# A change to a kernel

A Trainium2 kernel in raw Bass. Each change is traced through the code before it is run; then its result is given, and at the end why.

## The inputs

From the reference program:

~~~python
kernel_name = 'mk_seq_postln_d1_jaxref_r8_d5901f'
_drawn_inputs = setup_inputs
def setup_inputs(seed: int=0):
    np.random.seed(seed)
    _w = jnp.asarray
    def _L0_attn_setup():
        import jax, jax.numpy as jnp
        import numpy as np
        import math
        B, T, C = (2, 256, 256)
        NH, L = (16, 128)
        key = jax.random.key(seed)
        ks = jax.random.split(key, 7)
        s = 0.02
        return {'x': jax.random.normal(ks[0], (B, T, C), dtype=jnp.float32), 'W_lat': jax.random.normal(ks[1], (C, L), dtype=jnp.float32) * s, 'b_lat': jnp.zeros((L,), dtype=jnp.float32), 'W_d': jax.random.normal(ks[2], (C, NH * L), dtype=jnp.float32) * s, 'b_d': jnp.zeros((NH * L,), dtype=jnp.float32), 'W_proj': jax.random.normal(ks[3], (NH * L, C), dtype=jnp.float32) * s, 'b_proj': jnp.zeros((C,), dtype=jnp.float32)}
    _L0_attn_in = _L0_attn_setup()
    def _L0_ffn_setup():
        import jax, jax.numpy as jnp
        import numpy as np
        B, S, D, DFF = (4, 512, 256, 1024)
        CAPACITY_FACTOR = 0.5
        K = int(CAPACITY_FACTOR * S)
        key = jax.random.key(seed)
        ks = jax.random.split(key, 5)
        hidden_states = jax.random.normal(ks[0], (B, S, D), dtype=jnp.float32)
        router_weight = jax.random.normal(ks[1], (D,), dtype=jnp.float32) * 0.02
        router_bias = jnp.zeros((1,), dtype=jnp.float32)
        w1 = jax.random.normal(ks[2], (D, DFF), dtype=jnp.float32) * (1.0 / np.sqrt(D))
        b1 = jnp.zeros((DFF,), dtype=jnp.float32)
        w2 = jax.random.normal(ks[3], (DFF, D), dtype=jnp.float32) * (1.0 / np.sqrt(DFF))
        b2 = jnp.zeros((D,), dtype=jnp.float32)
        return {'hidden_states': hidden_states, 'router_weight': router_weight, 'router_bias': router_bias, 'w1': w1, 'b1': b1, 'w2': w2, 'b2': b2}
    _L0_ffn_in = _L0_ffn_setup()
    _d = {'L0_attn_x': _L0_attn_in['x'], 'L0_attn_W_lat': _L0_attn_in['W_lat'], 'L0_attn_b_lat': _L0_attn_in['b_lat'], 'L0_attn_W_d': _L0_attn_in['W_d'], 'L0_attn_b_d': _L0_attn_in['b_d'], 'L0_attn_W_proj': _L0_attn_in['W_proj'], 'L0_attn_b_proj': _L0_attn_in['b_proj'], 'L0_ffn_router_weight': _L0_ffn_in['router_weight'], 'L0_ffn_router_bias': _L0_ffn_in['router_bias'], 'L0_ffn_w1': _L0_ffn_in['w1'], 'L0_ffn_b1': _L0_ffn_in['b1'], 'L0_ffn_w2': _L0_ffn_in['w2'], 'L0_ffn_b2': _L0_ffn_in['b2']}
    _x0 = _d['L0_attn_x']
    _d['L0_attn_x'] = jax.random.normal(jax.random.fold_in(jax.random.key(seed), 1), (2, 512, 256), dtype=_x0.dtype)
    del _x0
    return _d
def setup_inputs(seed=0):
    import zlib
    import numpy as np
    out = dict(_drawn_inputs(seed))
    spreads = {'L0_attn_b_lat': (0.0, 0.1),
     'L0_attn_b_d': (0.0, 2.0),
     'L0_attn_b_proj': (0.0, 0.1),
     'L0_ffn_b1': (0.0, 0.596),
     'L0_ffn_b2': (0.0, 0.411)}
    factors = {'L0_attn_W_d': 6.639}
    for name, (base, spread) in spreads.items():
        noise = np.random.default_rng([zlib.crc32(name.encode()), seed]).standard_normal(out[name].shape)
        drawn = base * np.exp(spread * noise) if base else spread * noise
        out[name] = jnp.asarray(drawn.astype(out[name].dtype))
    for name, factor in factors.items():
        out[name] = (out[name] * factor).astype(out[name].dtype)
    return out
~~~

## The kernel

This version passes the check below. Parts that the changes do not touch are left out, as marked.

~~~python
import math
from contextlib import ExitStack
import concourse.bass as bass
from concourse import mybir
F32 = mybir.dt.float32
F32R = mybir.dt.float32r
U32 = mybir.dt.uint32
BF16 = mybir.dt.bfloat16
ACT = mybir.ActivationFunctionType
ALU = mybir.AluOpType
P = 128
BATCH, SEQ, DIM = 2, 512, 256
HEADS, LAT = 16, 128
FFN = 1024
KEEP = SEQ // 2
TILES = SEQ // P
CH = DIM // P
FCH = FFN // P
RCH = KEEP // P
# ... lines 20 to 23 left out
P_OFF = [P * (j * (j + 1) // 2) for j in range(TILES)]
# ... lines 25 to 27 left out
def mk_layer_kernel(nc, x, W_lat, b_lat, W_d, b_d, W_proj, b_proj, router_w, router_b,
                    w1, b1, w2, b2, out):
    with ExitStack() as top:
        def sb(name, shape, dt=F32, stack=top):
            return stack.enter_context(nc.sbuf_tensor(name, shape, dt))
# ... lines 33 to 46 left out
        ident = sb("ident", [P, P])
        ident_r = sb("ident_r", [P, P], F32R)
# ... lines 49 to 53 left out
        B_LAT, B_ONE, BIASES = HEADS, HEADS + 1, HEADS + 1 + FCH
        bias_rows = sb("bias_rows", [BIASES, P])
        bias_cols = sb("bias_cols", [P, BIASES])
# ... lines 57 to 71 left out
        squared = sb("squared", [P, TILES, DIM])
        dots = sb("dots", [P, BATCH, TILES])
        score = sb("score", [P, BATCH, TILES])
        score_row = sb("score_row", [P, SEQ])
        beats = sb("beats", [P, TILES, SEQ], BF16)
# ... lines 77 to 81 left out
        half_tanh = sb("half_tanh", [P, BATCH, TILES])
        x1_hi = sb("x1_hi", [P, TILES, DIM], F32R)
        x1_lo = sb("x1_lo", [P, TILES, DIM], F32R)
        sel = sb("sel", [P, TILES, KEEP], F32R)
        bank = [top.enter_context(nc.psum_tensor(f"bank{i}", [P, 512], F32)) for i in range(6)]
        ps_s3, ps_s2, ps_s10, ps_t0, ps_t1, ps_y = bank
        ps_q = ps_s3
        ps_out = top.enter_context(nc.psum_tensor("ps_out", [P, TILES, DIM], F32))
        def sems(name):
            return [sem(f"{name}{b}") for b in range(BATCH)]
        x_in = [[sem(f"x_in{b}_{half}") for half in range(2)] for b in range(BATCH)]
        wd_in, wp_in = sems("wd_in"), sems("wp_in")
        wlat_in, bias_in, rows_in, w1_in, w2_in = (sem(n) for n in ("wlat_in", "bias_in", "rows_in", "w1_in", "w2_in"))
        still_filled, filled, ident_done, ident_r_done, consts = (
            sem(n) for n in ("still_filled", "filled", "ident_done", "ident_r_done", "consts"))
        bias_turned, bias_done = sem("bias_turned"), sem("bias_done")
        wlat_hi_done, wlat_split = sem("wlat_hi_done"), sem("wlat_split")
        x_turned, x_hi_done, x_split, x1_started = sem("x_turned"), sem("x_hi_done"), sem("x_split"), sem("x1_started")
        kT_ready, kT_done, kT_hi_done, kT_split = (
            sem(n) for n in ("kT_ready", "kT_done", "kT_hi_done", "kT_split"))
        k_turned, k_last_done, k_hi_done, k_split = (
            sem(n) for n in ("k_turned", "k_last_done", "k_hi_done", "k_split"))
        wd_hi_done, wd_split = sem("wd_hi_done"), sem("wd_split")
        wp_hi_done, wp_split = sem("wp_hi_done"), sem("wp_split")
        wf_hi_done, wf_split = sem("wf_hi_done"), sem("wf_split")
        q_ready, q_first_done, q_hi_done, q_lo_done = (
            sem(n) for n in ("q_ready", "q_first_done", "q_hi_done", "q_lo_done"))
        mask_done = sem("mask_done")
        scores_ready, negmax_done, exp_done, rinv_done = (
            sem(n) for n in ("scores_ready", "negmax_done", "exp_done", "rinv_done"))
# ... lines 112 to 134 left out
            sem(n) for n in ("minus_mean_done", "squares_done", "last_var_done"))
        sum_done, stored, routed = sems("sum_done"), sems("stored"), sems("routed")
        def wait(eng, s, value):
# ... lines 138 to 149 stand in the diff
        k_lo = [sb(f"k_lo{b}", [P, TILES - 1, LAT], F32R, att) for b in range(BATCH)]
        k_last = [sb(f"k_last{b}", [P, LAT], F32, att) for b in range(BATCH)]
        wd_raw = [sb(f"wd_raw{s}", [P, CH, LAT], F32, att) for s in range(2)]
        wd_hi = [sb(f"wd_hi{s}", [P, CH, LAT], F32R, att) for s in range(2)]
        wd_lo = [sb(f"wd_lo{s}", [P, CH, LAT], F32R, att) for s in range(2)]
        wp_raw = [sb(f"wp_raw{s}", [P, DIM], F32, att) for s in range(2)]
        wp_hi = [sb(f"wp_hi{s}", [P, DIM], F32R, att) for s in range(2)]
        wp_lo = [sb(f"wp_lo{s}", [P, DIM], F32R, att) for s in range(2)]
        qT_first = [sb(f"qT_first{s}", [P, P], F32, att) for s in range(2)]
        qT_hi = [sb(f"qT_hi{s}", [P, SEQ], F32R, att) for s in range(2)]
        qT_lo = [sb(f"qT_lo{s}", [P, SEQ], F32R, att) for s in range(2)]
        yT_hi, yT_lo = sb("yT_hi", [P, SEQ], F32R, att), sb("yT_lo", [P, SEQ], F32R, att)
        last_yT_hi, last_yT_lo = sb("last_yT_hi", [P, SEQ], F32R, att), sb("last_yT_lo", [P, SEQ], F32R, att)
        words = ExitStack()
        probs = [sb(f"probs{s}", [P, P_COLS], F32, words) for s in range(2)]
        words.close()
        prob_words = [sb(f"prob_words{s}", [P, P_COLS], F32R, att) for s in range(2)]
# ... lines 167 to 177 left out
        score_bank = {3: ps_s3[:, :], 2: ps_s2[:, 0:3 * P], 1: ps_s10[:, 2 * P:4 * P], 0: ps_s10[:, 0:P]}
        turns = [([0], ps_t0, ps_t0[:, :], slice(PT_OFF[0], PT_OFF[0] + 4 * P)),
                 ([1], ps_t1, ps_t1[:, 0:3 * P], slice(PT_OFF[1], PT_OFF[1] + 3 * P)),
                 ([3, 2], ps_t0, ps_t0[:, P:3 * P], slice(PT_OFF[2], PT_OFF[2] + 2 * P))]
        def yT_of(at):
            return (last_yT_hi, last_yT_lo) if at.fixed == UNITS + 1 else (yT_hi, yT_lo)
        class Period:
            def __init__(self, p, fixed, turn):
                self.p, self.fixed, self.turn = p, fixed, turn
            def live(self, k):
                return 0 <= self.fixed + k < UNITS
            def batch(self, k):
                return (self.fixed + k) // HEADS
            def place(self, k):
                return (self.fixed + k) % 2
            def use(self, k):
                return self.turn + (self.fixed + k) // 2
            def head(self, k):
# ... lines 196 to 201 stand in the diff
                for q in range(p, first):
                    body(Period(q, q, 0))
                if times:
                    with eng.Fori(0, times) as i:
# ... lines 206 to 212 stand in the diff
         AT_PUSH, AT_REST, AT_REST_2, AT_PICKED) = range(AT_OUT + 1, AT_OUT + 14)
        WF_PERIODS = range(13, 29)
        WF_PART = WF_COLS // len(WF_PERIODS)
        def x1_of(b):
            return x1[:, b * TILES:(b + 1) * TILES, :]
        hidden_banks = [[ps_s10[:, 0:KEEP], ps_s2[:, 0:KEEP], ps_s3[:, 0:KEEP]],
                        [ps_out[:, 0, :], ps_out[:, 2, :], ps_s2[:, 0:KEEP], ps_s3[:, 0:KEEP]]]
        def hidden_bank(b, f):
            return hidden_banks[b][f % len(hidden_banks[b])]
        def net_bank(b, r):
            return ((ps_y, ps_s10), (ps_t0, ps_t1))[b][r][:, 0:DIM]
        def chosen_bank(c):
            return (ps_s3, ps_s2)[c][:, 0:KEEP]
# ... lines 226 to 229 left out
        ps_kT = ps_out[:, 0:2, :].rearrange("p a d -> p (a d)")
        ps_k = ps_out[:, 2:4, :].rearrange("p a d -> p (a d)")
        block = top.enter_context(nc.Block())
        @block.sync
        def _(sp):
            wd = W_d.rearrange("(c p) n -> p c n", p=P)
            def load_wd(unit, place, head):
                wait(sp, wd_split, unit - 1)
                sp.dma_start(wd_raw[place][:], wd[:, :, bass.ds(head * LAT, LAT)]).then_inc(wd_in[place], 16)
            def load_wp(unit, place, head):
                wait(sp, wp_split, unit - 1)
                sp.dma_start(wp_raw[place][:], W_proj[bass.ds(head * LAT, LAT), :]).then_inc(wp_in[place], 16)
# ... lines 242 to 246 left out
            sp.dma_start(wlat_raw[:], W_lat.rearrange("(c p) l -> p c l", p=P)).then_inc(wlat_in, 16)
            load_wd(0, 0, 0)
            sp.dma_start(bias_rows[0:HEADS, :], b_d.rearrange("(h l) -> h l", l=LAT)).then_inc(bias_in, 16)
            sp.dma_start(bias_rows[B_LAT:B_LAT + 1, :], b_lat.rearrange("(a l) -> a l", a=1)).then_inc(bias_in, 16)
            sp.dma_start(bias_rows[B_ONE:B_ONE + FCH, :], b1.rearrange("(f l) -> f l", l=P)).then_inc(bias_in, 16)
# ... lines 252 to 254 left out
            for dst, src in ((bproj_all, b_proj), (b2_all, b2), (rw_all, router_w), (rb_all, router_b)):
                n = src.shape[0]
                sp.dma_start(dst[:], src.rearrange("(a n) -> a n", a=1).broadcast_to([P, n])).then_inc(rows_in, 16)
# ... lines 258 to 287 left out
        def _(pe):
            def product(dst, left, right, first=True, last=True, check=False):
                (lh, ll), (rh, rl) = left, right
                pe.matmul(dst, lh, rh, start=first, stop=False, skip_group_check=check)
                pe.matmul(dst, lh, rl, start=False, stop=False, skip_group_check=check)
                return pe.matmul(dst, ll, rh, start=False, stop=last, skip_group_check=check)
            def turn_x(b):
                for half in range(2):
                    pe.wait_ge(x_in[b][half], 16)
                    for c in range(CH):
                        dst = (ps_t0, ps_t1)[c]
# ... lines 299 to 349 stand in the diff
                    if j == 3:
                        wait(pe, q_lo_done, p + 1)
                    if j:
                        wait(pe, negmax_done, p * 4 - {3: 3, 2: 2, 1: 0}[j])
                    t = slice(j * P, (j + 1) * P)
                    if j:
                        last = product(dst, (qT_hi[s][:, t], qT_lo[s][:, t]), (kT_hi[b][:, 0:n], kT_lo[b][:, 0:n]))
                    else:
                        wait(pe, q_first_done, p + 1)
                        last = pe.matmul(dst, qT_first[s][:, :], kT[b][:, 0:P], start=True, stop=True)
                    if j != 1:
                        last.then_inc(scores_ready, 1)
            def turn(at, n):
                p, s = at.p, at.place(-1)
                tiles, dst, _, _ = turns[n]
                if n == 0:
                    wait(pe, norm_act, p)
                    wait(pe, norm_dve, p * 3)
                wait(pe, pt_lo_done, p * 3 - (3, 4, 2)[n])
                if n == 1 and at.fixed - 1 in (AT_TURN, AT_RANK):
# ... lines 370 to 377 stand in the diff
                        last = pe.transpose(dst[:, a:a + P].bitcast(F32R), prob_words[s][:, P_OFF[j] + i * P:P_OFF[j] + (i + 1) * P], ident_r[:, :])
                        a += P
                last.then_inc(pt_ready, 1)
            def queries(at):
                b, s = at.batch(1), at.place(1)
                wait(pe, wd_split, at.p + 2)
                wait(pe, negmax_done, at.p * 4 + 1)
                for c in range(CH):
                    last = product(ps_q[:, :], (wd_hi[s][:, c, :], wd_lo[s][:, c, :]),
                                   (xT_hi[b][:, c, :], xT_lo[b][:, c, :]), c == 0, c == CH - 1)
                last.then_inc(q_ready, 1)
            def project(at):
                b, s = at.batch(-2), at.place(-2)
                y_hi, y_lo = yT_of(at)
                head = at.fixed - 2 - b * HEADS
                wait(pe, wp_split, at.p - 1)
                wait(pe, y_lo_done, at.p - 1)
                if head == 0:
                    if b == 0:
                        pe.wait_ge(k_split, BATCH)
                        pe.wait_ge(kT_done, BATCH)
                        pe.wait_ge(kT_split, BATCH)
                for j in range(TILES):
# ... lines 401 to 403 left out
                    last = product(ps_out[:, j, :], (y_hi[:, t], y_lo[:, t]), (wp_hi[s][:, :], wp_lo[s][:, :]),
                                   b == 0 and head == 0 and j % 2 == 0, head == HEADS - 1, True)
                    if j == 1 and at.fixed == LAST - 1:
                        last.then_inc(proj_half, 1)
                last.then_inc(proj_done, 1)
            def values(at):
# ... lines 410 to 414 left out
                if at.fixed == AT_PICKED:
                    pe.wait_ge(xs_split[0], CH)
# ... lines 417 to 423 left out
                pe.matmul(ps_y[:, SEQ - P:], k_last[b][:, :], pT_last[:, :], start=False, stop=True).then_inc(y_ready, 1)
            def turn_scores(b, dst):
                pe.wait_ge(score_done[b], 1)
                for j in range(TILES):
                    last = pe.transpose(dst[:, j * P:(j + 1) * P], score[:, b, j:j + 1].to_broadcast([P, P]), ident[:, :])
                last.then_inc(score_turned[b], 1)
            def rank_cols(b, dst):
                pe.wait_ge(compared[b], TILES)
                for j in range(TILES):
                    for i in range(j + 1):
                        last = pe.matmul(dst[:, j:j + 1], beats[:, i, j * P:(j + 1) * P], ones_bf[:, 0:1],
                                         start=(i == 0), stop=(i == j))
                last.then_inc(rank_ready[b], 1)
            def turn_picked():
                pe.wait_ge(picked_in[0], 16)
                pe.wait_ge(y_lo_done, AT_PICKED - 1)
                for c in range(CH):
                    for r in range(RCH):
                        last = pe.transpose(ps_y[:, c * KEEP + r * P:c * KEEP + (r + 1) * P].bitcast(F32R),
                                            picked[:, 0, r, c * P:(c + 1) * P], ident_r[:, :])
                last.then_inc(gathered[0], 1)
            def gather():
                pe.wait_ge(gelu_done[0], FCH)
                for j in range(TILES):
                    pe.wait_ge(x1_split[j // 2], 1)
                    pe.wait_ge(sel_done, j + 1)
                    for c in range(CH):
                        cs = slice(c * P, (c + 1) * P)
                        pe.matmul(chosen_bank(c), x1_hi[:, j, cs], sel[:, j, :], start=(j == 0), stop=False,
                                  skip_group_check=True)
                        last = pe.matmul(chosen_bank(c), x1_lo[:, j, cs], sel[:, j, :], start=False,
                                         stop=(j == TILES - 1), skip_group_check=True)
                        if j == TILES - 1:
                            last.then_inc(gathered[1], 1)
            def hidden(b, fs):
                for f in fs:
# ... lines 460 to 468 left out
                    for c in range(CH):
# ... lines 470 to 472 left out
                        last = product(hidden_bank(b, f), (wf_hi[:, w], wf_lo[:, w]),
                                       (xs_hi[:, b, c, :], xs_lo[:, b, c, :]), c == 0, c == CH - 1)
                    last.then_inc(hid_ready[b], 1)
            def net_out(b, r, fs=range(FCH)):
                for f in fs:
                    if f == 0:
                        if b:
                            pe.wait_ge(rank_done[1], 1)
                        elif r:
# ... lines 482 to 486 left out
                    w = slice(W2_AT + f * DIM, W2_AT + (f + 1) * DIM)
                    t = slice(r * P, (r + 1) * P)
                    last = product(net_bank(b, r), (hid_hi[:, b, f, t], hid_lo[:, b, f, t]),
                                   (wf_hi[:, w], wf_lo[:, w]), f == 0, f == FCH - 1)
# ... lines 491 to 500 stand in the diff
                    turn(at, 0)
                    turn(at, 1)
                if at.fixed == AT_PICKED:
# ... lines 504 to 516 stand in the diff
                    project(at)
                    turn(at, 2)
                elif at.live(-1):
                    hidden(0, range(1, 3))
                    turn(at, 2)
                if at.live(-1):
# ... lines 523 to 538 left out
            gather()
            net_out(0, 1, range(3, FCH))
            hidden(1, range(FCH))
            for r in range(RCH):
                net_out(1, r)
        @block.scalar
        def _(act):
            def split_queries(k, place, head):
# ... lines 547 to 554 stand in the diff
                for c in range(CH):
                    act.wait_ge(x_turned, CH * b + c + 1)
                    act.copy(xT_hi[b][:, c, :], (ps_t0, ps_t1)[c][:, :]).then_inc(x_hi_done, 1)
            def kT_high(b):
                act.wait_ge(*((kT_done, b + 1) if b else (kT_ready, 1)))
                act.activation(kT_hi[b][:, :], ps_kT, ACT.Identity, bias=bias_cols[:, B_LAT:B_LAT + 1],
                               scale=1.0).then_inc(kT_hi_done, 1)
            def k_high(b):
                act.wait_ge(k_turned, b + 1)
# ... lines 564 to 574 stand in the diff
                    wait(act, negmax_done, at.p * 4 + 4 - j)
                    act.activation(p_tile(s, j), p_tile(s, j), ACT.Exp, bias=negmax[:, s, j:j + 1],
                                   scale=-1.0, accum_out=sums[:, s, j:j + 1]).then_inc(exp_done, 1)
            def turned(at, n):
                wait(act, pt_ready, at.p * 3 - 2 + n)
                if n == 2:
                    act.copy(pT_last[:, :], ps_t0[:, 0:P]).then_inc(pt_last_done, 1)
                act.copy(pT_hi[:, turns[n][3]], turns[n][2]).then_inc(pt_hi_done, 1)
            def period(at):
                p = at.p
                if at.live(-2):
                    wait(act, y_ready, p - 1)
                    if at.fixed != UNITS + 1:
                        wait(act, proj_done, p - 2)
                    act.copy(yT_of(at)[0][:, :], ps_y[:, :]).then_inc(y_hi_done, 1)
                if at.fixed - 1 == AT_TURN:
# ... lines 591 to 598 stand in the diff
                    turned(at, 1)
                if at.fixed == AT_PICKED:
                    act.wait_ge(gathered[0], 1)
                    act.mul(xs_hi[:, 0, :, :].rearrange("p c k -> p (c k)"), ps_y[:, :], 0.5).then_inc(xs_hi_done[0], 1)
# ... lines 603 to 605 left out
                if at.live(0):
                    exps(at, (3,))
                if at.fixed == AT_STATS:
# ... lines 609 to 617 stand in the diff
                    gelu(0, 1)
                if at.live(0):
                    exps(at, (1, 0))
                    wait(act, rinv_done, p + 1)
# ... lines 622 to 628 stand in the diff
                act.copy(ps_out[:, 2 * half:2 * half + 2, :],
                         x1[:, TILES + 2 * half:TILES + 2 * half + 2, :]).then_inc(x_seeded, 1)
            def x1_high(half):
                act.wait_ge(ln_done[1], 2 * half + 2)
                act.copy(x1_hi[:, 2 * half:2 * half + 2, :],
                         x1[:, TILES + 2 * half:TILES + 2 * half + 2, :]).then_inc(x1_hi_done, 1)
            def row_of_scores(b, src):
                act.wait_ge(score_turned[b], 1)
                if b == 0:
                    act.copy(score_row[:, :], src[:, :]).then_inc(score_row_done[b], 1)
                act.activation(half_tanh[:, b, :], score[:, b, :], ACT.Tanh, bias=0.0, scale=0.5).then_inc(tanh_done[b], 1)
            def gelu(b, f):
# ... lines 641 to 643 left out
                act.activation(hid[:, f, :], hidden_bank(b, f), ACT.Gelu_apprx_tanh,
                               bias=bias_cols[:, B_ONE + f:B_ONE + f + 1], scale=1.0).then_inc(gelu_done[b], 1)
            def hidden_high(b, f):
                act.wait_ge(gelu_done[b], f + 1)
                act.copy(hid_hi[:, b, f, :], hid[:, f, :]).then_inc(hid_hi_done[b], 1)
# ... lines 649 to 654 left out
            def chosen():
                for c in range(CH):
# ... lines 657 to 669 left out
            for r in range(RCH):
                act.wait_ge(sum_done[1], r + 1)
                act.activation(squared[:, r, :], z[:, 1, r, :], ACT.Square, bias=z_sum[:, 1, r:r + 1],
                               scale=-float(DIM), accum_out=squares[:, r:r + 1]).then_inc(squares_done, 1)
        @block.vector
        def _(dve):
            def queries_low(k, place, head):
                wait(dve, q_hi_done, k + 1)
                dve.scalar_tensor_tensor(qT_lo[place][:, P:], ps_q[:, P:], bias_cols[:, bass.ds(head, 1)],
                                         qT_hi[place][:, P:].bitcast(F32), ALU.add, ALU.subtract).then_inc(q_lo_done, 1)
            dve.memset(still[:, :], 0.0).then_inc(still_filled, 1)
            def x_low(b, c):
# ... lines 682 to 690 stand in the diff
                dve.scalar_tensor_tensor(kT_lo[b][:, :], ps_kT, bias_cols[:, B_LAT:B_LAT + 1],
                                         kT_hi[b][:, :].bitcast(F32), ALU.add, ALU.subtract).then_inc(kT_split, 1)
            def k_low(b):
                dve.wait_ge(k_hi_done, b + 1)
                dve.tensor_tensor(k_lo[b][:, :, :], ps_k[:, 0:SEQ - P].rearrange("p (j l) -> p j l", l=LAT),
# ... lines 696 to 712 stand in the diff
                for j in js:
                    dve.tensor_tensor_reduce(p_tile(s, j), score_bank[j], mask_row[:, (TILES - 1 - j) * P:],
                                             -SCALE, -MASKED, ALU.add, ALU.min,
                                             accum_out=negmax[:, s, j:j + 1]).then_inc(negmax_done, 1)
            def turned(at, n):
                wait(dve, pt_hi_done, at.p * 3 - 2 + n)
                _, _, src, dst = turns[n]
                dve.tensor_tensor(pT_lo[:, dst], src, pT_hi[:, dst].bitcast(F32), ALU.subtract).then_inc(pt_lo_done, 1)
            def period(at):
# ... lines 722 to 724 left out
                if at.live(0):
                    wait(dve, scores_ready, p * 3 + 1)
                if at.live(-2):
                    wait(dve, y_hi_done, p - 1)
                    y_hi, y_lo = yT_of(at)
                    dve.tensor_tensor(y_lo[:, :], ps_y[:, :], y_hi[:, :].bitcast(F32),
                                      ALU.subtract).then_inc(y_lo_done, 1)
# ... lines 732 to 738 stand in the diff
                    wait(dve, scores_ready, p * 3 + 2)
                if at.live(-1):
# ... lines 741 to 746 stand in the diff
                if at.fixed == AT_PICKED:
                    dve.wait_ge(xs_hi_done[0], 1)
                    dve.scalar_tensor_tensor(xs_lo[:, 0, :, :].rearrange("p c k -> p (c k)"), ps_y[:, :], 0.5,
                                             xs_hi[:, 0, :, :].rearrange("p c k -> p (c k)").bitcast(F32),
# ... lines 751 to 765 stand in the diff
                    wait(dve, exp_done, p * 4 + 4)
                    dve.reciprocal(rinv[:, s, :], sums[:, s, :]).then_inc(rinv_done, 1)
                if at.fixed == 1:
                    kT_low(1)
                if at.live(0):
                    wait(dve, rinv_done, p + 1)
# ... lines 772 to 777 stand in the diff
                    layernorm_stats(0, 0, (2,))
                if at.fixed == AT_VARIANCE:
                    aggregate(0, 0, (2, 3))
# ... lines 781 to 830 left out
            def take_out(half):
# ... lines 832 to 834 left out
                dve.tensor_tensor(x1[:, t, :], ps_out[:, t, :], x1[:, t, :], ALU.add).then_inc(out_taken, 1)
# ... lines 836 to 855 left out
            def variance(b, which, half):
# ... lines 857 to 859 left out
                if which:
                    dve.tensor_scalar(ve[:, k, t], mv[:, k, t, 1], EPS, None, ALU.add).then_inc(var_done[b], 1)
                else:
                    dve.tensor_scalar(ve[:, k, t], mv[:, k, t, 1], EPS, 0.25, ALU.add, ALU.mult).then_inc(var_done[b], 1)
            def layernorm_apply(b, which, tiles):
# ... lines 865 to 868 left out
                for j in tiles:
                    r = rows_of(b, which, j)
                    dst = (x1[:, b * TILES + j, :], z_all[:, b * TILES + j, :], z[:, b, j % RCH, :])[which]
# ... lines 872 to 903 left out
            def ranks(b, src):
                dve.wait_ge(rank_ready[b], 1)
                dve.wait_ge(lost_done[b], 1)
                dst = rank[:, :] if b else rank_no[:, 0, :]
# ... lines 908 to 916 left out
            def gates(b):
                dve.wait_ge(tanh_done[b], 1)
                dve.tensor_scalar(x1_row[:, b * TILES:(b + 1) * TILES, GATE], half_tanh[:, b, :], 0.5, 0.5,
                                  ALU.mult, ALU.add).then_inc(gate_done[b], 1)
            def chosen_low():
                for c in range(CH):
                    dve.wait_ge(xs_hi_done[1], c + 1)
                    dve.scalar_tensor_tensor(xs_lo[:, 1, c, :], chosen_bank(c), 0.5, xs_hi[:, 1, c, :].bitcast(F32),
                                             ALU.mult, ALU.subtract).then_inc(xs_split[1], 1)
# ... lines 926 to 946 left out
            dve.tensor_tensor(x1_lo[:, 2:TILES, :], x1[:, TILES + 2:2 * TILES, :], x1_hi[:, 2:TILES, :].bitcast(F32),
                              ALU.subtract).then_inc(x1_split[1], 1)
# ... lines 949 to 956 left out
            def hidden_low(f):
                dve.wait_ge(hid_hi_done[1], f + 1)
                dve.tensor_tensor(hid_lo[:, 1, f, :], hid[:, f, :], hid_hi[:, 1, f, :].bitcast(F32),
                                  ALU.subtract).then_inc(hid_split[1], 1)
# ... lines 961 to 973 left out
            for r in range(RCH):
                dve.scalar_tensor_tensor(z[:, 1, r, :], b2_all[:, :], gate(1, r), picked_words(1, r, 0, DIM),
                                         ALU.mult, ALU.add).then_inc(z_begun[1], 1)
            add_up(1, 0)
            def last_variance(r):
                dve.wait_ge(squares_done, r + 1)
                dve.tensor_scalar(ve[:, 2 * BATCH + 1, r:r + 1], squares[:, r:r + 1], 1.0 / DIM ** 3, EPS,
                                  ALU.mult, ALU.add).then_inc(last_var_done, 1)
# ... lines 982 to 985 left out
            def last_apply(r):
                dve.wait_ge(rstd_done[1], 4 + r + 1)
                dve.wait_ge(minus_mean_done, r + 1)
                dve.tensor_scalar(z[:, 1, r, :], z[:, 1, r, :], minus_mean[:, r:r + 1], rstd[:, 2 * BATCH + 1, r:r + 1],
                                  ALU.add, ALU.mult).then_inc(ln_done[1], 1)
# ... lines 991 to 998 left out
        def _(pool):
            def split(hi, lo, src, hi_done, split_done, number):
                nothing = zero[0:src.shape[0], 0:src.free_size()]
                if len(src.shape) == 3:
                    nothing = nothing.rearrange("p (a c) -> p a c", a=src.shape[1])
                pool.tensor_tensor(hi, src, nothing, ALU.add).then_inc(hi_done, 1)
                wait(pool, hi_done, number + 1)
                pool.tensor_tensor(lo, src, hi.bitcast(F32), ALU.subtract).then_inc(split_done, 1)
            def split_wd(unit, place, use):
                wait(pool, wd_in[place], (use + 1) * 16)
                wait(pool, q_ready, unit - 1)
                split(wd_hi[place][:], wd_lo[place][:], wd_raw[place][:], wd_hi_done, wd_split, unit)
            pool.memset(ident[:, :], 0.0).then_inc(filled, 1)
            pool.memset(zero[:, :], 0.0).then_inc(filled, 1)
# ... lines 1013 to 1019 stand in the diff
            pool.memset(later[:, :], 1.0).then_inc(filled, 1)
            pool.wait_ge(filled, 4)
            last = mask_row[:, SEQ - P:]
            pool.affine_select(out=last, in_=last, compare_op=ALU.is_ge, fill=MASKED, base=0,
# ... lines 1024 to 1029 stand in the diff
                if at.live(2):
                    split_wd(at.p + 2, at.place(2), at.use(2))
                if at.live(-1):
                    s = at.place(-1)
# ... lines 1034 to 1038 left out
                if at.fixed == 13:
# ... lines 1040 to 1044 left out
                    pool.iota(behind[:, :], pattern=[[-P, TILES]], base=SEQ - 1, channel_multiplier=-1,
# ... lines 1046 to 1063 left out
            def start_x1(b):
# ... lines 1065 to 1067 left out
                pool.tensor_tensor(x1_of(b), x_nat[:, b * TILES:(b + 1) * TILES, :],
                                   bproj_all[:, :].unsqueeze(1).broadcast_to([P, TILES, DIM]),
                                   ALU.add).then_inc(x1_started, 1)
# ... lines 1071 to 1076 left out
            def x1_low(half):
                t = slice(2 * half, 2 * half + 2)
                pool.wait_ge(x1_hi_done, half + 1)
                pool.tensor_tensor(x1_lo[:, t, :], x1[:, TILES + 2 * half:TILES + 2 * half + 2, :],
                                   x1_hi[:, t, :].bitcast(F32), ALU.subtract).then_inc(x1_split[half], 1)
# ... lines 1082 to 1089 left out
            def begin_z():
                pool.wait_ge(picked_in[0], 16)
                pool.wait_ge(rows_in, 64)
                for r in range(RCH):
                    pool.tensor_scalar(z[:, 0, r, :], b2_all[:, :], gate(0, r), None, ALU.mult).then_inc(b2_gated, 1)
                    pool.wait_ge(b2_gated, r + 1)
                    pool.tensor_tensor(z[:, 0, r, :], z[:, 0, r, :], picked_words(0, r, 0, DIM),
                                       ALU.add).then_inc(z_begun[0], 1)
# ... lines 1098 to 1103 left out
            def hidden_low(f):
                pool.wait_ge(hid_hi_done[0], f + 1)
                pool.tensor_tensor(hid_lo[:, 0, f, :], hid[:, f, :], hid_hi[:, 0, f, :].bitcast(F32),
                                   ALU.subtract).then_inc(hid_split[0], 1)
# ... lines 1108 to 1142 left out
~~~

## The check

Each version is built for the chip and then run in the instruction-level simulator with its race detector on. The run must end, and the outputs must be finite and agree with the reference within bounds. A version can fail by a data race, a semaphore race, a deadlock, NaN or inf, wrong values, a read of memory that it has not written, or a refusal by the build. The simulator fills memory that was never written with NaN and refuses most reads of bytes that still belong to an earlier tile.

## Change 1, to the kernel above

~~~diff
--- before.py
+++ after.py
@@ -138,12 +138,18 @@
             if not isinstance(value, int) or value > 0:
                 eng.wait_ge(s, value)
         att = ExitStack()
-        x_nat = sb("x_nat", [P, BATCH * TILES, DIM], F32, att)
+        raw = ExitStack()
+        x_nat = sb("x_nat", [P, BATCH * TILES, DIM], F32, raw)
+        raw.close()
+        x_words = sb("x_words", [P, BATCH * TILES, DIM], F32R, att)
         wlat_raw = sb("wlat_raw", [P, CH, LAT], F32, att)
         wlat_hi, wlat_lo = sb("wlat_hi", [P, CH, LAT], F32R, att), sb("wlat_lo", [P, CH, LAT], F32R, att)
         xT_hi = [sb(f"xT_hi{b}", [P, CH, SEQ], F32R, att) for b in range(BATCH)]
         xT_lo = [sb(f"xT_lo{b}", [P, CH, SEQ], F32R, att) for b in range(BATCH)]
-        kT = [sb(f"kT{b}", [P, SEQ], F32, att) for b in range(BATCH)]
+        k_rows = ExitStack()
+        kT = [sb(f"kT{b}", [P, SEQ], F32, k_rows) for b in range(BATCH)]
+        k_rows.close()
+        kT_words = [sb(f"kT_words{b}", [P, SEQ], F32R, att) for b in range(BATCH)]
         kT_hi = [sb(f"kT_hi{b}", [P, SEQ], F32R, att) for b in range(BATCH)]
         kT_lo = [sb(f"kT_lo{b}", [P, SEQ], F32R, att) for b in range(BATCH)]
         k_hi = [sb(f"k_hi{b}", [P, TILES - 1, LAT], F32R, att) for b in range(BATCH)]
@@ -196,6 +202,7 @@
                 return self.p + (k - self.batch(k) * HEADS)
         LOOPS = [(3, 5)]
         LAST = UNITS + 2
+        FIRST = 0
         def periods(eng, body):
             p = -1
             for first, times in LOOPS + [(LAST, 0)]:
@@ -206,7 +213,7 @@
                         for q in range(first, first + 2):
                             body(Period(i * 2 + q, q, i))
                 p = first + 2 * times
-        WAKING, AWAKE = 6, 3
+        WAKING, AWAKE = 6, 2
         CONSTS = 6
         AT_OUT = HEADS + 1
         (AT_STATS, AT_STATS_2, AT_VARIANCE, AT_DOTS, AT_SCORE, AT_TURN, AT_COMPARE, AT_COMPARE_2, AT_RANK,
@@ -299,51 +306,83 @@
                         if b and half == 0:
                             pe.wait_ge(x_split, c + 1)
                         for j in range(2 * half, 2 * half + 2):
-                            last = pe.transpose(dst[:, j * P:(j + 1) * P],
-                                                x_nat[:, b * TILES + j, c * P:(c + 1) * P], ident[:, :])
+                            last = pe.transpose(dst[:, j * P:(j + 1) * P].bitcast(F32R),
+                                                x_words[:, b * TILES + j, c * P:(c + 1) * P], ident_r[:, :])
                         if half:
                             last.then_inc(x_turned, 1)
-            def project_k(b):
+            def project_k_first():
+                w_hi, w_lo, x_hi, x_lo = wlat_hi, wlat_lo, xT_hi[0], xT_lo[0]
+                pe.wait_ge(wlat_hi_done, 1)
+                pe.wait_ge(x_hi_done, 1)
+                pe.matmul(ps_kT, w_hi[:, 0, :], x_hi[:, 0, :], start=True, stop=False, skip_group_check=True)
+                pe.wait_ge(bias_in, 48)
+                pe.transpose(ps_s2[:, 0:BIASES], bias_rows[:, :], ident[0:BIASES, 0:BIASES]).then_inc(bias_turned, 1)
+                pe.wait_ge(x_split, 1)
+                pe.matmul(ps_kT, w_hi[:, 0, :], x_lo[:, 0, :], start=False, stop=False, skip_group_check=True)
+                pe.wait_ge(x_hi_done, 2)
+                pe.matmul(ps_kT, w_hi[:, 1, :], x_hi[:, 1, :], start=False, stop=False, skip_group_check=True)
                 pe.wait_ge(wlat_split, 1)
-                if b:
-                    pe.wait_ge(kT_done, b)
-                    pe.wait_ge(kT_split, b)
                 for c in range(CH):
-                    pe.wait_ge(x_split, CH * b + c + 1)
+                    pe.matmul(ps_kT, w_lo[:, c, :], x_hi[:, c, :], start=False, stop=False, skip_group_check=True)
+                pe.wait_ge(x_split, CH)
+                pe.matmul(ps_kT, w_hi[:, 1, :], x_lo[:, 1, :], start=False, stop=True,
+                          skip_group_check=True).then_inc(kT_ready, 1)
+            def project_k_second():
+                pe.wait_ge(kT_done, 1)
+                pe.wait_ge(kT_split, 1)
+                for c in range(CH):
+                    pe.wait_ge(x_split, CH + c + 1)
                     last = product(ps_kT, (wlat_hi[:, c, :], wlat_lo[:, c, :]),
-                                   (xT_hi[b][:, c, :], xT_lo[b][:, c, :]), c == 0, c == CH - 1)
+                                   (xT_hi[1][:, c, :], xT_lo[1][:, c, :]), c == 0, c == CH - 1)
                 last.then_inc(kT_ready, 1)
             def turn_k(b):
                 pe.wait_ge(kT_done, b + 1)
                 if b:
                     pe.wait_ge(k_split, b)
                 for j in range(TILES):
-                    last = pe.transpose(ps_k[:, j * P:(j + 1) * P], kT[b][:, j * P:(j + 1) * P], ident[:, :])
+                    last = pe.transpose(ps_k[:, j * P:(j + 1) * P].bitcast(F32R),
+                                        kT_words[b][:, j * P:(j + 1) * P], ident_r[:, :])
                 last.then_inc(k_turned, 1)
             def keep_awake(times):
                 for _ in range(times):
                     pe.matmul(ps_s3[:, :], still[:, 0:P], still[:, :], start=True, stop=True)
             pe.wait_ge(still_filled, 1)
             keep_awake(WAKING)
-            pe.wait_ge(ident_done, 1)
+            pe.wait_ge(ident_r_done, 1)
             turn_x(0)
-            pe.wait_ge(bias_in, 48)
-            pe.transpose(ps_s2[:, 0:BIASES], bias_rows[:, :], ident[0:BIASES, 0:BIASES]).then_inc(bias_turned, 1)
             keep_awake(AWAKE)
-            project_k(0)
+            project_k_first()
             pe.wait_ge(wd_split, 1)
             for c in range(CH):
                 last = product(ps_q[:, :], (wd_hi[0][:, c, :], wd_lo[0][:, c, :]),
                                (xT_hi[0][:, c, :], xT_lo[0][:, c, :]), c == 0, c == CH - 1)
             last.then_inc(q_ready, 1)
             turn_x(1)
-            turn_k(0)
             pe.wait_ge(bias_done, 1)
+            def first_scores():
+                wide = {j: (slice(j * P, (j + 1) * P), slice(0, (j + 1) * P)) for j in (3, 2)}
+                q_hi, q_lo, k_hi_t, k_lo_t = qT_hi[0], qT_lo[0], kT_hi[0], kT_lo[0]
+                pe.wait_ge(kT_hi_done, 1)
+                pe.wait_ge(q_hi_done, 1)
+                for j in (3, 2):
+                    t, n = wide[j]
+                    pe.matmul(score_bank[j], q_hi[:, t], k_hi_t[:, n], start=True, stop=False, skip_group_check=True)
+                    if j == 3:
+                        pe.wait_ge(kT_split, 1)
+                    pe.matmul(score_bank[j], q_hi[:, t], k_lo_t[:, n], start=False, stop=False, skip_group_check=True)
+                pe.wait_ge(q_lo_done, 1)
+                for j in (3, 2):
+                    t, n = wide[j]
+                    pe.matmul(score_bank[j], q_lo[:, t], k_hi_t[:, n], start=False, stop=True,
+                              skip_group_check=True).then_inc(scores_ready, 1)
             def scores(at, js):
                 p, b, s = at.p, at.batch(0), at.place(0)
                 if at.fixed == b * HEADS:
                     pe.wait_ge(kT_split, b + 1)
-                    pe.wait_ge(kT_done, b + 1)
+                    if b == 0 and 0 in js:
+                        pe.wait_ge(kT_done, 1)
+                    if b:
+                        pe.wait_ge(kT_done, 2)
                 for j in js:
                     n = (j + 1) * P
                     dst = score_bank[j]
@@ -370,8 +409,6 @@
                     pe.wait_ge({AT_TURN: score_row_done, AT_RANK: rank_done}[at.fixed - 1][0], 1)
                 if at.fixed == 1 and n < CH:
                     pe.wait_ge(x_split, CH + n + 1)
-                if at.fixed == 1:
-                    pe.wait_ge(ident_r_done, 1)
                 a = 0
                 for i in tiles:
                     for j in range(i, TILES):
@@ -491,10 +528,10 @@
                     if f == FCH - 1:
                         last.then_inc(net_ready[b], 1)
             def period(at):
-                if at.live(0):
+                if at.fixed == 0:
+                    first_scores()
+                elif at.live(0):
                     scores(at, (3, 2))
-                if at.fixed == 1:
-                    turn_k(1)
                 if at.fixed == UNITS:
                     hidden(0, range(0, 1))
                 if at.live(-1):
@@ -504,13 +541,17 @@
                     turn_picked()
                 if at.live(0):
                     scores(at, (1, 0))
+                if at.fixed == 0:
+                    turn_k(0)
                 if at.live(1) and at.fixed >= 0:
                     queries(at)
                 if at.live(1):
                     if at.live(-1):
                         turn(at, 2)
                     if at.fixed == 0:
-                        project_k(1)
+                        project_k_second()
+                    if at.fixed == 1:
+                        turn_k(1)
                     if at.live(-2):
                         project(at)
                 elif at.live(0):
@@ -547,8 +588,9 @@
                 wait(act, q_ready, k + 1)
                 wait(act, scores_ready, k * 3 - 3)
                 bias = bias_cols[:, bass.ds(head, 1)]
-                act.activation(qT_first[place][:, :], ps_q[:, 0:P], ACT.Identity, bias=bias,
-                               scale=1.0).then_inc(q_first_done, 1)
+                if not (isinstance(k, int) and k == FIRST):
+                    act.activation(qT_first[place][:, :], ps_q[:, 0:P], ACT.Identity, bias=bias,
+                                   scale=1.0).then_inc(q_first_done, 1)
                 act.activation(qT_hi[place][:, P:], ps_q[:, P:], ACT.Identity, bias=bias,
                                scale=1.0).then_inc(q_hi_done, 1)
             def x_high(b):
@@ -564,11 +606,15 @@
                 act.copy(k_last[b][:, :], ps_k[:, SEQ - P:]).then_inc(k_last_done, 1)
                 act.copy(k_hi[b][:, :, :], ps_k[:, 0:SEQ - P].rearrange("p (j l) -> p j l", l=LAT)).then_inc(k_hi_done, 1)
             x_high(0)
+            act.wait_ge(wd_in[0], 16)
+            act.copy(wd_hi[0][:], wd_raw[0][:]).then_inc(wd_hi_done, 1)
             act.wait_ge(bias_done, 1)
             kT_high(0)
-            split_queries(0, 0, 0)
+            split_queries(FIRST, 0, 0)
+            act.wait_ge(kT_split, 1)
+            act.activation(kT[0][:, :], ps_kT, ACT.Identity, bias=bias_cols[:, B_LAT:B_LAT + 1],
+                           scale=1.0).then_inc(kT_done, 1)
             x_high(1)
-            k_high(0)
             def exps(at, js):
                 s = at.place(0)
                 for j in js:
@@ -591,8 +637,6 @@
                     row_of_scores(0, ps_t1)
                 if at.fixed == AT_STATS:
                     seed(0)
-                if at.fixed == 1:
-                    k_high(1)
                 if at.live(-1):
                     wait(act, y_ready, p - 1)
                     turned(at, 0)
@@ -609,9 +653,11 @@
                     seed(1)
                 if at.live(0):
                     exps(at, (2,))
+                if at.fixed == 1:
+                    turned(at, 2)
                 if at.live(1) and at.fixed >= 0:
                     split_queries(p + 1, at.place(1), at.head(1))
-                if at.live(-1):
+                if at.live(-1) and at.fixed != 1:
                     turned(at, 2)
                 if at.fixed == UNITS:
                     gelu(0, 0)
@@ -622,7 +668,10 @@
                     act.mul(p_tile(at.place(0), 3), p_tile(at.place(0), 3),
                             rinv[:, at.place(0), 3:4]).then_inc(norm_act, 1)
                 if at.fixed == 0:
+                    k_high(0)
                     kT_high(1)
+                if at.fixed == 1:
+                    k_high(1)
             def seed(half):
                 act.wait_ge(out_taken, half + 1)
                 act.wait_ge(x1_started, BATCH)
@@ -682,9 +731,9 @@
                 dve.wait_ge(x_hi_done, CH * b + c + 1)
                 dve.tensor_tensor(xT_lo[b][:, c, :], (ps_t0, ps_t1)[c][:, :],
                                   xT_hi[b][:, c, :].bitcast(F32), ALU.subtract).then_inc(x_split, 1)
-            def kT_bias(b):
-                dve.wait_ge(kT_ready, b + 1)
-                dve.tensor_scalar(kT[b][:, :], ps_kT, bias_cols[:, B_LAT:B_LAT + 1], None,
+            def kT_bias():
+                dve.wait_ge(kT_ready, 2)
+                dve.tensor_scalar(kT[1][:, :], ps_kT, bias_cols[:, B_LAT:B_LAT + 1], None,
                                   ALU.add).then_inc(kT_done, 1)
             def kT_low(b):
                 dve.wait_ge(kT_hi_done, b + 1)
@@ -696,17 +745,15 @@
                                   k_hi[b][:, :, :].bitcast(F32), ALU.subtract).then_inc(k_split, 1)
             dve.wait_ge(wlat_in, 16)
             dve.tensor_copy(wlat_hi[:], wlat_raw[:]).then_inc(wlat_hi_done, 1)
-            dve.wait_ge(wlat_hi_done, 1)
-            dve.tensor_tensor(wlat_lo[:], wlat_raw[:], wlat_hi[:].bitcast(F32), ALU.subtract).then_inc(wlat_split, 1)
             for c in range(CH):
                 x_low(0, c)
             dve.wait_ge(bias_turned, 1)
             dve.tensor_copy(bias_cols[:, :], ps_s2[:, 0:BIASES]).then_inc(bias_done, 1)
             dve.wait_ge(bias_done, 1)
             kT_low(0)
-            kT_bias(0)
             queries_low(0, 0, 0)
-            x_low(1, 0)
+            dve.tensor_scalar(qT_first[0][:, :], ps_q[:, 0:P], bias_cols[:, 0:1], None,
+                              ALU.add).then_inc(q_first_done, 1)
             dve.wait_ge(mask_done, 1)
             def maxima(at, js):
                 s = at.place(0)
@@ -732,7 +779,7 @@
                 if at.live(0):
                     maxima(at, (3,))
                 if at.fixed == 1:
-                    k_low(1)
+                    k_low(0)
                 if at.fixed == AT_STATS:
                     take_out(1)
                 if at.live(0):
@@ -741,6 +788,9 @@
                     turned(at, 0)
                 if at.live(0):
                     maxima(at, (2,))
+                    if at.fixed == 0:
+                        x_low(1, 0)
+                        x_low(1, 1)
                     wait(dve, scores_ready, p * 3 + 3)
                 if at.live(-1):
                     turned(at, 1)
@@ -751,15 +801,12 @@
                                              ALU.mult, ALU.subtract).then_inc(xs_split[0], CH)
                 if at.live(0):
                     maxima(at, (1, 0))
-                if at.fixed == 0:
-                    x_low(1, 1)
-                    k_low(0)
                 middle_piece(at)
+                if at.fixed == 1:
+                    turned(at, 2)
                 if at.live(1) and at.fixed >= 0:
                     queries_low(p + 1, at.place(1), at.head(1))
-                if at.fixed == 0:
-                    kT_bias(1)
-                if at.live(-1):
+                if at.live(-1) and at.fixed != 1:
                     turned(at, 2)
                 s = at.place(0)
                 if at.live(0):
@@ -772,6 +819,10 @@
                     for j in (2, 1, 0):
                         dve.tensor_scalar(p_tile(s, j), p_tile(s, j), rinv[:, s, j:j + 1], None,
                                           ALU.mult).then_inc(norm_dve, 1)
+                if at.fixed == 0:
+                    kT_bias()
+                if at.fixed == 1:
+                    k_low(1)
                 last_piece(at)
             def middle_piece(at):
                 if at.fixed == AT_STATS_2:
@@ -1013,7 +1064,6 @@
             pool.wait_ge(filled, 2)
             pool.affine_select(out=ident[:, :], in_=ident[:, :], compare_op=ALU.not_equal, fill=1.0, base=0,
                                pattern=[[-1, P]], channel_multiplier=1).then_inc(ident_done, 1)
-            split_wd(0, 0, 0)
             pool.wait_ge(ident_done, 1)
             pool.tensor_tensor(ident_r[:, :], ident[:, :], zero[:, 0:P], ALU.add).then_inc(ident_r_done, 1)
             pool.memset(mask_row[:, :], 0.0).then_inc(filled, 1)
@@ -1024,6 +1074,10 @@
                                pattern=[[-1, P]], channel_multiplier=1).then_inc(mask_done, 1)
             pool.affine_select(out=later[:, 0:P], in_=later[:, 0:P], compare_op=ALU.is_gt, fill=0.0,
                                base=0, pattern=[[1, P]], channel_multiplier=-1).then_inc(consts, 1)
+            pool.wait_ge(wlat_hi_done, 1)
+            pool.tensor_tensor(wlat_lo[:], wlat_raw[:], wlat_hi[:].bitcast(F32), ALU.subtract).then_inc(wlat_split, 1)
+            pool.wait_ge(wd_hi_done, 1)
+            pool.tensor_tensor(wd_lo[0][:], wd_raw[0][:], wd_hi[0][:].bitcast(F32), ALU.subtract).then_inc(wd_split, 1)
             def period(at):
                 if at.live(-1):
                     wait(pool, norm_dve, at.p * 3)
~~~

### Trace

1. The hunks, in order.
- Allocation: `x_nat` and `kT` go on stacks closed at once; `x_words` and `kT_words` (F32R, same shapes) follow.
- Constants: `FIRST = 0`; `AWAKE` goes from 3 to 2.
- PE prologue: `turn_x` and `turn_k` use F32R words and `ident_r`. `project_k` is divided into `project_k_first` and `project_k_second`. The bias transpose moves inside the first; `turn_k(0)` leaves the prologue; `first_scores` is new.
- `turn`: the `ident_r_done` wait goes.
- PE period: `first_scores()` at fixed 0; `project_k_second` takes the place of `project_k(1)`; `turn_k(0)` and `turn_k(1)` move.
- ACT: `qT_first` is skipped for unit 0; ACT now writes `wd_hi[0]` and `kT[0]`; `k_high` and `turned(at, 2)` move.
- DVE: `kT_bias` serves batch 1 only; `wlat_lo` is removed; DVE writes `qT_first[0]`; `x_low(1, c)` and `k_low` move.
- Pool: `split_wd(0, 0, 0)` is removed; `wlat_lo` and `wd_lo[0]` are added.

2. Aliases. `raw.close()` stands directly before `x_words`, and the shapes are equal: 8 x 256 x 4 = 8192 bytes per partition. The two `kT` tensors of 2048 bytes are likewise followed by two `kT_words` of the same size. This is the form of `probs` and `prob_words`. The transposes wait for `x_in` and `kT_done`, which cover the writes under the old names. Both transpose operands are F32R and the output is bitcast to F32R, as for `prob_words`.

3. `ident_r`. Pool writes it after `ident_done`; PE runs `pe.wait_ge(ident_r_done, 1)` before `turn_x(0)`. The wait dropped from `turn` is covered by this earlier one, and it implies `ident_done` for the bias transpose.

4. `project_k_first`. The six products for the two chunks are all present: hi-hi 0, hi-lo 0, hi-hi 1, lo-hi 0 and 1, hi-lo 1. The first has `start=True`, the others accumulate in `ps_kT`. Waits are `wlat_hi_done` 1, `x_hi_done` 1 then 2, `x_split` 1 then 2, `wlat_split` 1. The bias transpose goes to another bank, `ps_s2`, so it clears no bits in `ps_kT`. Every product has its source.

5. Is there a cycle over the bias? DVE does `wlat_hi`, `x_low(0, 0)` and `x_low(0, 1)`, then waits for `bias_turned`. PE reaches that transpose with `x_hi_done` 1 and `wlat_hi_done` 1 only. ACT does both `x_high` copies before it waits for `bias_done`. Nothing closes a cycle.

6. `wd` of unit 0. ACT waits `wd_in[0]` 16, writes `wd_hi[0]` and raises `wd_hi_done` to 1. Pool waits for that, writes `wd_lo[0]` and raises `wd_split` to 1; PE waits for `wd_split` 1. Pool's unit 1 split comes later in Pool order, behind its wait for 1, and waits for 2. The two increments of `wd_hi_done` are therefore ordered. `load_wd(2)` waits `wd_split` 1, after both readers of `wd_raw[0]`.

7. `kT[0]`. ACT writes `kT_hi[0]` from `ps_kT`, DVE waits `kT_hi_done` 1 and reads `ps_kT`, then ACT waits `kT_split` 1 and reads it again for `kT[0]`. The accesses to the bank alternate under semaphores. `project_k_second` waits `kT_done` 1 and `kT_split` 1 before it overwrites the bank.

8. The start of the query bank. The prologue product fills `ps_q[:, :]`, and the code says `ps_q = ps_s3`. ACT waits `q_ready` 1, reads `ps_q[:, P:]` into `qT_hi[0]` and raises `q_hi_done` to 1. DVE then runs `wait(dve, q_hi_done, k + 1)` with k = 0 and reads `ps_q[:, P:]` for `qT_lo[0]`, raising `q_lo_done`. After that DVE reads `ps_q[:, 0:P]` for `qT_first[0]`, raising `q_first_done`.

9. Who writes that bank next? `score_bank` has `3: ps_s3[:, :]`, all 512 columns. The old `scores` ran `if j == 3: wait(pe, q_lo_done, p + 1)` before its first product. In `first_scores` the waits before the first matmul are `kT_hi_done` 1 and `q_hi_done` 1, and the loop starts with j = 3: `pe.matmul(score_bank[j], ..., start=True, ...)`. That overwrites `ps_s3` columns 0 to 511.

10. Could some other wait order DVE's reads before it? The preceding PE waits are `bias_done` 1, passed by DVE before `queries_low`, and those of `turn_x(1)`: `x_in[1]` and `x_split` 1 and 2, raised by `x_low(0, c)`, also earlier on DVE. `kT_hi_done` and `q_hi_done` are both ACT's. `kT_split` 1 comes after the first j = 3 matmul, and `kT_low(0)` precedes `queries_low` in DVE order anyway. `pe.wait_ge(q_lo_done, 1)` stands only before the last matmuls. No line orders the write after the read.

11. In numbers: `q_hi_done` = 1 releases both PE's matmul into `ps_s3` and DVE's read of `ps_q[:, P:]`. If PE wins, `qT_lo[0]` becomes scores plus bias minus `qT_hi[0]`. The `qT_first[0]` read is later still, and even the final j = 3 matmul waits for `q_lo_done`, not `q_first_done`. The Trainium skill's PSUM page says a TensorE write and a VectorE read of one bank and quadrant at once collide, without arbitration.

12. The remaining moves. At fixed 0, `turn_k(0)` needs `kT_done` 1. DVE's `kT_bias` waits `kT_ready` 2 and raises `kT_done` to 2, behind PE's wait for 1. ACT's `kT_high(1)` waits for 2, and DVE's `kT_low(1)` at fixed 1 waits `kT_hi_done` 2. PE's `turn_k(1)` waits `k_split` 1 from `k_low(0)`, which DVE reaches at fixed 1 after the first maxima. `project_k_second` waits `x_split` 3 and 4, raised after `maxima(2)`. No cycle appears.

13. Weighing. Aliases, split products and the moved `k` work are ordered. The unguarded write of `ps_s3` in `first_scores` against DVE's two reads of `ps_q` is missing an order on every schedule, and one semaphore value releases both sides. Wrong values would follow from it, but the unordered access is met first. The forecast is a data race in the PSUM bank `ps_s3`.

Verdict before the run: it fails with a data race (chance of passing: 4 in 100).

### Result

The version failed with a data race.

~~~text
PsumBankConflict: PSUM bank conflict (core 0): PE WRITE(bank0) and the earlier DVE READ(bank0) both use PSUM bank 0, partitions 0-31, and nothing orders them: the earlier instruction is DVE instruction #8 and engine PE is only synchronized with DVE instructions through #5.
Prior Instruction I-3057 : DVE TensorScalarPtr out=[dt.float32@qT_first0_set:[[128, 128], [1, 128]]] in=[dt.float32@bank0_set:[[512, 128], [1, 128]], dt.float32@bias_cols_set:[[25, 128], [1, 1]]] op0=AluOpType.add reverse0=False op1=AluOpType.bypass reverse1=False apply_transpose=False is_tensor_scalar_addr=False is_scalar_tensor_tensor=False is_tensor_tensor_scan=False negate_second_output=False  update:S[q_first_done]++1
Current Instruction I-273 :  PE Matmult wait:S[q_hi_done]>=1 out=[dt.float32@bank0_set:[[512, 128], [1, 512]]] in=[dt.float32r@kT_hi0_set:[[512, 128], [1, 512]], dt.float32r@qT_hi0_set+384:[[512, 128], [1, 128]]] start_tensor_calc=True stop_tensor_calc=False tile_size=(128, 128) tile_position=(0, 0) 
  F
~~~

## Trying a fix

Steps 9 to 11 found it: `I-273`, `first_scores`' opening j = 3 matmul, follows only `q_hi_done`; `I-3057` is DVE #8, `qT_first[0]`, with PE synchronized through #5. The message is cut after `F`. Bank 3 needs `q_first_done`; bank 2 can go first.

~~~diff
--- before.py
+++ after.py
@@ -365,8 +365,10 @@
                 pe.wait_ge(kT_hi_done, 1)
                 pe.wait_ge(q_hi_done, 1)
-                for j in (3, 2):
+                for j in (2, 3):
                     t, n = wide[j]
+                    if j == 3:
+                        pe.wait_ge(q_first_done, 1)
                     pe.matmul(score_bank[j], q_hi[:, t], k_hi_t[:, n], start=True, stop=False, skip_group_check=True)
-                    if j == 3:
+                    if j == 2:
                         pe.wait_ge(kT_split, 1)
                     pe.matmul(score_bank[j], q_hi[:, t], k_lo_t[:, n], start=False, stop=False, skip_group_check=True)
~~~

DVE raises `q_first_done` after both its reads of `ps_q`, so the wait orders both before the overwrite. Bank 2 is `ps_s2`, whose bias read `bias_done` covers. The closing loop keeps 3 before 2, so `scores_ready` keeps its meaning. ACT's next `q_first_done` increment needs `q_ready` 2, raised later on PE, and DVE waits for nothing from `first_scores` there. A second fault in the moved `k` work or left-out lines remains the risk. Chance of passing: 84 in 100.

The patched version passed the check.

The run confirms that the patched order passes the simulator; the patched version was not run on a chip. The patch cures the fault: both DVE reads must precede the overwrite of bank 3. It gives up the j = 3 high products' start ahead of those reads and makes the later `q_lo_done` wait redundant. "follows only `q_hi_done`" is false: `pe.wait_ge(kT_hi_done, 1)` also precedes that matmul.

## Why change 1 failed

The deciding rule is on the PSUM skill page: two engines on one bank and quadrant need an order. That page has a TensorE write against a VectorE read raise `PSUM_COLLISION`, with readers mostly wrong, so a chip is exposed whenever the two overlap; this was not run there. Before the change, `wait(pe, q_lo_done, p + 1)` guarded the bank, and ACT wrote `qT_first` before raising `q_hi_done`.

The trace in hindsight. Steps 8 to 10 decided it: they found that no DVE increment orders the bank's overwrite after either DVE read.

Step 5 is false in "with `x_hi_done` 1 and `wlat_hi_done` 1 only": `pe.wait_ge(bias_in, 48)` stands directly before that transpose. Step 4's list of the waits in `project_k_first` leaves out the same wait. The absence of a cycle survives, since `bias_in` is raised by DMAs that SP issues before it waits for anything.

Step 13 overstates with "Wrong values would follow": the message lists the DVE read as the earlier access, so wrong values need PE to win or to overlap.

Step 2's cover by `x_in` and step 6's call `load_wd(2)` rested on left-out lines. The patched version's pass, which keeps the aliases and the moved `k` work, settles those doubts for the simulator.

To carry over. When a PE product is split and its semaphore waits are moved to later pieces, check that the first piece issued is ordered after every earlier access of another engine to its PSUM bank and quadrants, under whatever name, including an access that moved to another engine.
